# A change to a kernel

A Trainium2 kernel in raw Bass. Each change is traced through the code before it is run; then its result is given, and at the end why.

## The inputs

From the reference program:

~~~python
kernel_name = 'mk_gps_d1_gnn_r8_a39a78'
~~~

The reference program's inputs, by name, type and shape:

~~~text
x: float32 [6250, 256]
src: int32 [100000]
dst: int32 [100000]
L0_gnn_W: float32 [256, 256]
L0_gnn_conv_bias: float32 [256]
L0_gnn_ln_weight: float32 [256]
L0_gnn_ln_bias: float32 [256]
L0_gnn_prelu_a: float32 [1]
L0_mix_t: float32 [4]
L0_mix_w_qkv: float32 [256, 384]
L0_mix_mem_kv: float32 [2, 4, 32, 4]
L0_mix_w_out: float32 [128, 256]
L0_mix_b_out: float32 [256]
L0_mix_g_out: float32 [256]
L0_mix_g_pre: float32 [256]
L0_ffn_gamma: float32 [256]
L0_ffn_beta: float32 [256]
L0_ffn_Wr: float32 [256, 8]
L0_ffn_br: float32 [8]
L0_ffn_W1: float32 [8, 256, 512]
L0_ffn_b1: float32 [8, 512]
L0_ffn_W2: float32 [8, 512, 256]
L0_ffn_b2: float32 [8, 256]
~~~

## The kernel

This version passes the check below. Parts that the changes do not touch are left out, as marked.

~~~python
import concourse.bass as bass
from concourse import mybir
from contextlib import ExitStack
f32, i32, bf16 = mybir.dt.float32, mybir.dt.int32, mybir.dt.bfloat16
ALU, ACT, AX = mybir.AluOpType, mybir.ActivationFunctionType, mybir.AxisListType
P = 128
N, E, D = 6250, 100000, 256
NX, HID, EPS = 8, 512, 1e-5
HEADS, DH, MEM = 4, 32, 4
KC = D // P
HC = HID // P
T = -(-N // P)
TAIL = N - (T - 1) * P
NP = T * P
GC = 4
GE = GC * P
NG = -(-E // GE)
GH = NG // 2
WIN = 96
# ... lines 20 to 22 left out
ACCW = (N // WIN + 1) * WIN + 16
assert ACCW >= N + WIN and NG == 2 * GH and NG == 4 * T and NC % (2 * OHC) == 0 and T % 4 == 1
PADNODE = 8191
SW = -(-N // WIN)
# ... lines 27 to 32 stand in the diff
W1ROW = KC * HID + HC
# ... lines 34 to 41 stand in the diff
        def semaphore(phase, name):
            phase.append(nc.alloc_semaphore(name))
            return phase[-1]
# ... lines 45 to 48 left out
        R2 = sb("R2", [P, KC * NP])
        R3 = sb("R3", [P, KC * ACCW])
        RG = sb("RG", [P, 4 * W1ROW])
# ... lines 52 to 55 left out
        y_all = R2[:, :].rearrange("p (t f) -> p t f", f=D)
        acc = R3[:, :].rearrange("p (k n) -> p k n", k=KC)
        grows = RG[:, 0:16 * D].rearrange("p (s f) -> p s f", f=D)
# ... lines 59 to 61 left out
        idxb = sb("idxb", [P, 2, 16], i32)
# ... lines 63 to 68 left out
        iwin = sb("iwin", [P, P])
        valid = sb("valid", [P, 1])
# ... lines 71 to 102 left out
        slot = sb("slot", [P, 4, D])
        slotb = sb("slotb", [P, 2, D])
# ... lines 105 to 109 left out
        S_t = sb("S_t", [P, 2, GC, WIN])
        ps = [ctx.enter_context(nc.psum_tensor(f"ps{i}", [P, 512], f32)) for i in range(8)]
# ... lines 112 to 116 left out
            def done(self, ins):
                self.n = self.n + 1
                ins.then_inc(self.s, 1)
                self.eng.wait_ge(self.s, self.n)
# ... lines 121 to 127 left out
        dTi = R3[:, 7000:7000 + NC].bitcast(i32)
        hiI = R3[:, 7800:7800 + NC].bitcast(i32)
        loI = R3[:, 8600:8600 + NC].bitcast(i32)
        hiB = R3[:, 9400:9400 + NC // 2].bitcast(bf16)
        loB = R3[:, 9800:9800 + NC // 2].bitcast(bf16)
        iox = RG[:, 0:P * OHC // 2].bitcast(bf16).rearrange("p (j c) -> p j c", c=OHC)
        ohlo = [RG[:, 1000 + 1300 * k:1000 + 1300 * k + P * OHC // 2].bitcast(bf16)
                .rearrange("p (j c) -> p j c", c=OHC) for k in range(2)]
# ... lines 136 to 142 stand in the diff
        LASTG = E - (NG - 1) * GE
        phase = []
# ... lines 145 to 151 stand in the diff
            dv = semaphore(phase, "p_dve_order")
            pl = semaphore(phase, "p_pool_order")
# ... lines 154 to 165 left out
            zt_ps = semaphore(phase, "p_zT_psum")
            zt_ok = semaphore(phase, "p_zT_copied")
# ... lines 168 to 188 stand in the diff
                        sp.dma_start(table[bass.ds((i * UN + u) * P, P), :], slot[:, u, :]).then_inc(tw[u], 16)
                sp.wait_ge(z_ok, T)
# ... lines 191 to 197 stand in the diff
                    (wqkv[:, :, :], a_wqkv.rearrange("(k p) n -> p k n", p=P)),
                    (gw[:, :, :], a_gw.rearrange("(k p) n -> p k n", p=P)),
# ... lines 200 to 204 left out
                    (bout[:, :], a_bout.unsqueeze(0).to_broadcast([P, D])),
                    (gout[:, :], a_gout.unsqueeze(0).to_broadcast([P, D])),
                    (cbias[:, :], a_cb.unsqueeze(0).to_broadcast([P, D])),
                    (lnw[:, :], a_lnw.unsqueeze(0).to_broadcast([P, D])),
# ... lines 209 to 238 left out
            def _(pool):
                n = 0
                def step(ins):
                    nonlocal n
                    n += 1
                    ins.then_inc(pl, 1)
                    pool.wait_ge(pl, n)
                step(nc.gpsimd.memset(ident[:, :], 0.0))
                step(nc.gpsimd.affine_select(out=ident[:, :], in_=ident[:, :], compare_op=ALU.not_equal, fill=1.0,
                                             base=0, pattern=[[-1, P]], channel_multiplier=1))
# ... lines 249 to 255 left out
                step(nc.gpsimd.affine_select(out=tri[:, :], in_=ones[:, :], compare_op=ALU.is_gt, fill=0.0,
                                             base=0, pattern=[[1, P]], channel_multiplier=-1))
                step(nc.gpsimd.affine_select(out=valid[:, :], in_=ones[:, 0:1], compare_op=ALU.is_gt, fill=0.0,
                                             base=TAIL, pattern=[[0, 1]], channel_multiplier=-1))
# ... lines 260 to 265 left out
                nc.gpsimd.memset(acc[:, :, N:ACCW], 0.0).then_inc(pl, 1)
                nc.gpsimd.tensor_copy(acc[:, :, 0:N], zT[:, :, 0:N]).then_inc(pl, 1)
                pool.wait_ge(pl, n + 2)
            @block.tensor
            def _(pe):
# ... lines 271 to 294 left out
                nc.tensor.matmul(ps[7][:, 0:T], zeroB, zeroB[:, 0:T], start=False, stop=True).then_inc(deg_ok, 1)
                def flip(t, u):
                    pe.wait_ge(z_ok, t + 1)
                    pe.wait_ge(zt_ok, t + 1)
                    for k in range(KC):
                        last = nc.tensor.transpose(ps[u % 2][:, k * P:(k + 1) * P], slot[:, u, k * P:(k + 1) * P],
                                                   ident[:, :])
                    last.then_inc(zt_ps, 1)
                with nc.tensor.Fori(0, U) as i:
                    for u in range(UN):
                        flip(i * UN + u, u)
# ... lines 306 to 312 stand in the diff
                nc.vector.memset(dstrel[:, NG, :], -1.0)
                nc.vector.memset(zeroB, 0.0).then_inc(oh_ok, 1)
# ... lines 315 to 319 left out
                ch.done(nc.vector.tensor_reduce(cols[h, 0:2], dstf[h, :, :], AX.X, ALU.min))
# ... lines 321 to 347 left out
                with nc.vector.Fori(0, OHB // 2) as i:
                    for k in range(2):
# ... lines 350 to 354 left out
                        nc.vector.tensor_tensor(ohhi[k], hi.to_broadcast([P, T, OHC]), iox[:, 0:T, :],
                                                ALU.is_equal).then_inc(oh_ok, 1)
                for k in range(7):
                    v.wait_ge(x_in[k], 16 * (2 if k == 6 else 1))
# ... lines 359 to 398 left out
                def keep(t, u):
                    v.wait_ge(zt_ps, t + 1)
                    nc.vector.tensor_copy(zT[:, :, bass.ds(t * P, P)],
                                          ps[u % 2][:, 0:D].rearrange("p (k n) -> p k n", k=KC)).then_inc(zt_ok, 1)
# ... lines 403 to 408 left out
                nc.vector.tensor_copy(zT[:, :, (T - 1) * P:T * P],
                                      ps[0][:, 0:D].rearrange("p (k n) -> p k n", k=KC)).then_inc(zt_ok, 1)
# ... lines 411 to 421 left out
        phase = []
        with nc.Block() as block:
            got = [semaphore(phase, f"a_rows{k}") for k in range(16)]
            idx_ok = semaphore(phase, "a_indices")
            turns = semaphore(phase, "a_turns")
# ... lines 427 to 452 left out
            def _(pool):
                flat = srci[:, 0:NG, :].rearrange("p g c -> p (g c)")
                def turn(first, half, count):
                    pool.wait_ge(pe_done, first + 1)
                    nc.gpsimd.tensor_copy(idxb[:, half, :], flat[:, bass.ds(first * 4, 16)]).then_inc(idx_ok, 1)
                    pool.wait_ge(idx_ok, count)
                    pool.sem_inc(turns, 1)
                    for s in range(16):
                        if s % 4 == 0 and s:
                            pool.wait_ge(pe_done, first + (s // 4 + 1))
                            pool.sem_inc(turns, 1)
                        nc.gpsimd.indirect_dma_start(
                            out=grows[:, s, :], out_offset=None, in_=table,
                            in_offset=bass.IndirectOffsetOnAxis(ap=idxb[:, half, s:s + 1], axis=0),
                        ).then_inc(got[s], 16)
                with nc.gpsimd.Fori(0, NG // 8) as i:
                    for half in range(2):
                        turn(i * 8 + 4 * half, half, i * 2 + (half + 1))
                turn(NG - 4, 0, NG // 4)
            @block.tensor
            def _(pe):
                pe.sem_inc(pe_done, 4)
                def aggregate(g, r, turn):
                    pe.wait_ge(s_ok, g + 1)
                    pe.wait_ge(acc_ok, g + 1)
                    for h in range(KC):
                        for c in range(GC):
                            if h == 0:
                                pe.wait_ge(got[4 * r + c], turn * 16 + 16)
# ... lines 482 to 554 left out
            def _(act):
# ... lines 556 to 571 left out
                act.activation(emk, mk[:, :], ACT.Exp, bias=negM).then_inc(mem_ok, 1)
# ... lines 573 to 608 left out
            def _(v):
# ... lines 610 to 614 left out
                def onehots(g, r):
                    v.wait_ge(pe_done, g + 3)
                    nc.vector.tensor_tensor(
                        S_t[:, r % 2, :, :],
                        dstrel[:, bass.ds(g, 1), :].rearrange("p g c -> p (g c)").unsqueeze(2).to_broadcast([P, GC, WIN]),
                        iwin[:, 0:WIN].unsqueeze(1).to_broadcast([P, GC, WIN]), ALU.is_equal).then_inc(s_ok, 1)
# ... lines 621 to 683 left out
                def query_norm(t, u, link):
                    v.wait_ge(q_ev, t + 1)
                    q, top, tot = qsl[:, u, :], small[:, 8:12], small[:, 12:16]
# ... lines 687 to 692 left out
                    nc.vector.tensor_tensor(heads(ksl[:, u, :]), heads(q),
                                            tot.unsqueeze(2).to_broadcast([P, HEADS, DH]), ALU.mult).then_inc(q_n, 1)
# ... lines 695 to 709 left out
        phase = []
        with nc.Block() as block:
            rows_in = [semaphore(phase, f"s_rows{k}") for k in range(GC)]
            idx_ok = semaphore(phase, "s_indices")
            turns = semaphore(phase, "s_turns")
# ... lines 715 to 720 left out
            def _(pool):
                flag = nc.gpsimd.value_load(flag_i[0:1, 0:1], min_val=0, max_val=1)
                with nc.gpsimd.If(flag > 0):
                    with nc.gpsimd.Fori(0, NG) as g:
                        pool.wait_ge(sum_ok, g * SW + 1)
                        nc.gpsimd.tensor_copy(idxb[:, 0, 0:GC], srci[:, bass.ds(g, 1), :].rearrange("p g c -> p (g c)"))\
                            .then_inc(idx_ok, 1)
                        pool.wait_ge(idx_ok, g + 1)
                        pool.sem_inc(turns, 1)
                        for c in range(GC):
                            nc.gpsimd.indirect_dma_start(
                                out=grows[:, c, :], out_offset=None, in_=table,
                                in_offset=bass.IndirectOffsetOnAxis(ap=idxb[:, 0, c:c + 1], axis=0),
                            ).then_inc(rows_in[c], 16)
                        for c in range(GC):
                            pool.wait_ge(rows_in[c], g * 16 + 16)
            @block.tensor
            def _(pe):
                flag = nc.tensor.value_load(flag_i[0:1, 0:1], min_val=0, max_val=1)
                with nc.tensor.If(flag > 0):
                    with nc.tensor.Fori(0, NG) as g:
                        for c in range(GC):
                            pe.wait_ge(rows_in[c], g * 16 + 16)
                        for c in range(GC):
                            pe.wait_ge(rows_in[c], g * 16 + 16)
                        pe.sem_inc(turns, 1)
                        with nc.tensor.Fori(0, SW) as w:
                            pe.wait_ge(hot_ok, g * SW + w + 1)
                            for h in range(KC):
                                for c in range(GC):
                                    last = nc.tensor.matmul(window(2)[:, h, :], grows[:, c, h * P:(h + 1) * P],
                                                            S_t[:, 0, c, :], start=c == 0, stop=c == GC - 1)
                            last.then_inc(prod_ok, 1)
            @block.vector
            def _(v):
                v.sem_inc(sum_ok, 1)
                flag = nc.vector.value_load(flag_i[0:1, 0:1], min_val=0, max_val=1)
                with nc.vector.If(flag > 0):
                    with nc.vector.Fori(0, NG) as g:
# ... lines 760 to 762 left out
                        v.sem_inc(turns, 1)
                        with nc.vector.Fori(0, SW) as w:
                            nc.vector.tensor_tensor(S_t[:, 0, :, :], dcur.unsqueeze(2).to_broadcast([P, GC, WIN]),
                                                    iwin[:, 0:WIN].unsqueeze(1).to_broadcast([P, GC, WIN]),
                                                    ALU.is_equal).then_inc(hot_ok, 1)
# ... lines 768 to 778 left out
        phase = []
        with nc.Block() as block:
# ... lines 781 to 784 left out
            xb_ok = semaphore(phase, "c_x_plus_norm")
# ... lines 786 to 793 left out
            def _(sp):
                def x_tile(t, u, rows=P):
                    sp.wait_ge(res_ok, t + 1)
                    src_ = a_x[bass.ds(t * P, P), :] if rows == P else a_x[(T - 1) * P:N, :]
                    sp.dma_start(grows[0:rows, u, :], src_).then_inc(xs_in[u], 16)
                with nc.sync.Fori(0, U) as i:
                    for u in range(UN):
                        x_tile(i * UN + u, u)
                x_tile(T - 1, 0, TAIL)
            @block.scalar
            def _(act):
                act.wait_ge(root_in, 1)
                act.activation(sa[:, :], sc[:, :], ACT.Sqrt).then_inc(root_ok, 1)
                def tile(t, u, turn):
                    act.wait_ge(pr_ok, t + 1)
                    act.activation(slot[:, u, :].rearrange("p (k n) -> p k n", k=KC), acc[:, :, bass.ds(t * P, P)],
                                   ACT.Copy).then_inc(at_ok, 1)
                    act.wait_ge(xs_in[u], turn * 16 + 16)
                    act.activation(grows[:, u, :], grows[:, u, :], ACT.Identity, scale=x1s[:, bass.ds(t, 1)],
                                   bias=x1b[:, bass.ds(t, 1)]).then_inc(xb_ok, 1)
                with nc.scalar.Fori(0, U) as i:
                    for u in range(UN):
                        tile(i * UN + u, u, i)
                tile(T - 1, 0, U)
                act.wait_ge(root_in, 2)
                act.activation(small[:, 30:31], small[:, 31:32], ACT.Sqrt).then_inc(root_ok, 1)
            @block.tensor
            def _(pe):
                pe.sem_inc(pr_ok, 4)
                def tile(t, u):
                    pe.wait_ge(at_ok, t + 1)
                    pe.wait_ge(y_ok, t + 1)
                    for k in range(KC):
                        last = nc.tensor.matmul(ps[u % 2][:, 0:D], slot[:, u, k * P:(k + 1) * P], gw[:, k, :],
                                                start=k == 0, stop=k == KC - 1)
                    last.then_inc(pr_ok, 1)
                with nc.tensor.Fori(0, U) as i:
                    for u in range(UN):
                        tile(i * UN + u, u)
                tile(T - 1, 0)
                for n in range(2):
                    pe.wait_ge(part, n + 1)
                    nc.tensor.matmul(ps[2][:, n:n + 1], ones[:, :], small[:, 24 + n:25 + n], start=True,
                                     stop=True).then_inc(whole, 1)
            @block.gpsimd
            def _(pool):
                pool.sem_inc(res_ok, 4)
                def tile(t, u):
                    pool.wait_ge(xb_ok, t + 1)
                    pool.wait_ge(on_ok, t + 1)
                    row = o_all[:, bass.ds(t, 1), :].rearrange("p a f -> p (a f)")
                    nc.gpsimd.tensor_tensor(row, row, grows[:, u, :], ALU.add).then_inc(res_ok, 1)
                with nc.gpsimd.Fori(0, U) as i:
                    for u in range(UN):
                        tile(i * UN + u, u)
                tile(T - 1, 0)
            @block.vector
            def _(v):
# ... lines 852 to 916 left out
        L, M1, M2, MM, LA, LB, LC, LD = (lanes(k) for k in range(8))
        rt = R3[:, room + 8 * T * NX:]
        top, sec, w1c, w2c = rt[:, 0:T], rt[:, T:2 * T], x1s, x1b
        r8, eb = rt[:, 2 * T:2 * T + NX], rt[:, 2 * T + NX:2 * T + 2 * NX]
# ... lines 921 to 930 stand in the diff
            y1 = semaphore(phase, "r_scaled")
            y2 = semaphore(phase, "r_shifted")
# ... lines 933 to 940 left out
            n_ok = semaphore(phase, "r_n_ready")
            keep = [semaphore(phase, f"r_n_kept{k}") for k in range(4)]
# ... lines 943 to 946 left out
            ex_in = semaphore(phase, "r_exp_in")
            ex_ok = semaphore(phase, "r_exp_done")
# ... lines 949 to 966 stand in the diff
                def negative(t, u):
                    act.wait_ge(y2, t + 1)
                    act.activation(slotb[:, u % 2, :], slot[:, 2 + u % 2, :], ACT.Relu, scale=-1.0).then_inc(ng_ok, 1)
                with nc.scalar.Fori(0, U) as i:
# ... lines 971 to 977 left out
                def norm(t, u, turn):
                    act.wait_ge(keep[u], turn * 16)
                    act.wait_ge(f_ps, t + 1)
                    act.activation(slot[:, u, :], o_all[:, bass.ds(t, 1), :].rearrange("p a f -> p (a f)"),
                                   ACT.Identity, scale=zs_s[:, bass.ds(t, 1)],
                                   bias=zs_b[:, bass.ds(t, 1)]).then_inc(n_ok, 1)
# ... lines 984 to 987 left out
                norm(T - 1, 0, U)
                act.wait_ge(ex_in, 1)
                act.activation(w2c[:, :], sec, ACT.Exp).then_inc(ex_ok, 1)
            @block.gpsimd
            def _(pool):
                def residual(t, u):
                    pool.wait_ge(y2, t + 1)
                    row = o_all[:, bass.ds(t, 1), :].rearrange("p a f -> p (a f)")
                    nc.gpsimd.tensor_tensor(row, row, slot[:, 2 + u % 2, :], ALU.add).then_inc(xa_ok, 1)
                with nc.gpsimd.Fori(0, U) as i:
# ... lines 998 to 1013 stand in the diff
                    pe.wait_ge(n_ok, t + 1)
                    pe.wait_ge(f_ok, t + 1)
                    for k in range(KC):
                        last = nc.tensor.transpose(ps[u % 2][:, k * P:(k + 1) * P], slot[:, u, k * P:(k + 1) * P],
                                                   ident[:, :])
                    last.then_inc(f_ps, 1)
                def logits(t, u):
                    pe.wait_ge(f_ok, t + 3)
                    pe.wait_ge(l_ok, t + 1)
                    for k in range(KC):
                        last = nc.tensor.matmul(ps[2 + u % 2][:, 0:NX], uT[u % 2][:, k * P:(k + 1) * P], wr[:, k, :],
# ... lines 1025 to 1027 left out
                with nc.tensor.Fori(0, U) as i:
                    for u in range(UN):
                        flip(i * UN + (u + 1), (u + 1) % UN)
                        logits(i * UN + u, u)
                logits(T - 1, 0)
                pe.wait_ge(hot, 1)
# ... lines 1034 to 1041 stand in the diff
                def scale_shift(t, u):
                    nc.vector.tensor_tensor(slot[:, u % 2, :], y_all[:, bass.ds(t, 1), :].rearrange("p a f -> p (a f)"),
                                            aw, ALU.mult).then_inc(y1, 1)
                    v.wait_ge(y1, t + 1)
                    if not (isinstance(t, int) and t < 2):
                        v.wait_ge(xa_ok, t - 1)
                    nc.vector.tensor_tensor(slot[:, 2 + u % 2, :], slot[:, u % 2, :], bw, ALU.add).then_inc(y2, 1)
                def finish(t, u):
# ... lines 1050 to 1052 left out
                    nc.vector.scalar_tensor_tensor(row, slotb[:, u % 2, :], a1, row, ALU.mult, ALU.add).then_inc(x_ok, 1)
# ... lines 1054 to 1089 left out
                def widen(t, u):
                    v.wait_ge(f_ps, t + 5)
                    for k in range(KC):
                        last = nc.vector.tensor_scalar(uT[u % 2][:, k * P:(k + 1) * P], ps[u % 2][:, k * P:(k + 1) * P],
                                                       gamma[:, k:k + 1], beta[:, k:k + 1], ALU.mult, ALU.add)
                    last.then_inc(f_ok, 1)
                def collect(t, u):
                    v.wait_ge(l_ps, t + 1)
                    nc.vector.tensor_tensor(L[:, bass.ds(t, 1), :].rearrange("p a f -> p (a f)"),
                                            ps[2 + u % 2][:, 0:NX], brr[:, :], ALU.add).then_inc(l_ok, 1)
# ... lines 1100 to 1138 left out
                ch.done(nc.vector.tensor_scalar(mask[:, 0:T], iwin[:, 0:T], float(P), None, ALU.mult))
                ev = LD.rearrange("p t e -> p (t e)").rearrange("p (e t) -> p e t", e=NX)
                ch.done(nc.vector.tensor_tensor(ev, cnt.unsqueeze(2).to_broadcast([P, NX, T]),
                                                mask[:, 0:T].unsqueeze(1).to_broadcast([P, NX, T]), ALU.is_gt))
                ch.done(nc.vector.tensor_reduce(tl, ev, AX.X, ALU.add))
                ch.done(nc.vector.tensor_copy(cumt, tl))
                for e in range(1, NX):
                    ch.done(nc.vector.tensor_tensor(cumt[:, e:e + 1], cumt[:, e:e + 1], cumt[:, e - 1:e], ALU.add))
                ch.done(nc.vector.tensor_tensor(eb, cumt, tl, ALU.subtract))
                ch.done(nc.vector.tensor_scalar(eb, eb, float(P), None, ALU.mult))
# ... lines 1149 to 1165 stand in the diff
        yr = R2[:, 4 * D:8 * D].rearrange("p (s f) -> p s f", s=4)
        ur = R2[:, 8 * D:10 * D].rearrange("p (s k n) -> p s k n", s=2, k=KC)
        hr = R2[:, 10 * D:10 * D + 2 * HID].rearrange("p (s h n) -> p s h n", s=2, h=HC)
        b2s = R2[:, 16 * D:16 * D + NX * D].rearrange("p (e f) -> p e f", e=NX)
        phase = []
        with nc.Block() as block:
            b2_in = semaphore(phase, "e_b2_in")
            x_in = [semaphore(phase, f"e_x{k}") for k in range(4)]
            w_in = [semaphore(phase, f"e_w{k}") for k in range(4)]
            xt_ps = semaphore(phase, "e_xT_psum")
            u_ok = semaphore(phase, "e_xT_ready")
            h_ps = semaphore(phase, "e_h_psum")
            h_ok = semaphore(phase, "e_gelu")
# ... lines 1179 to 1184 stand in the diff
            def _(sp):
                sp.dma_start(R2[:, 16 * D:16 * D + NX * D], a_b2.unsqueeze(0).to_broadcast([P, NX * D])).then_inc(b2_in, 16)
# ... lines 1187 to 1193 stand in the diff
                with nc.sync.Fori(0, LOOPS) as i:
                    for u in range(4):
# ... lines 1196 to 1202 stand in the diff
                pe.sem_inc(u_ok, 2)
                pe.sem_inc(y_ps, 2)
                def flip(t, s, turn):
                    pe.wait_ge(x_in[s], turn * 16 + 16)
                    pe.wait_ge(u_ok, t + 1)
                    for k in range(KC):
                        last = nc.tensor.transpose(psX[s % 2][:, k * P:(k + 1) * P], xr[:, s, k * P:(k + 1) * P],
                                                   ident[:, :])
                    last.then_inc(xt_ps, 1)
                def hidden(t, s, turn):
                    pe.wait_ge(w_in[s], turn * 16 + 16)
                    pe.wait_ge(u_ok, t + 3)
# ... lines 1215 to 1221 left out
                def rows(t, s):
# ... lines 1223 to 1240 left out
            def _(act):
                act.sem_inc(h_ok, 4)
                def gelu(t, s):
                    act.wait_ge(h_ps, t + 1)
                    act.wait_ge(y_ps, t + 1)
                    for h in range(HC):
                        last = act.activation(hr[:, s % 2, h, :], psH[s % 2][:, h * P:(h + 1) * P], ACT.Gelu,
                                              bias=w1r[:, s, KC * HID + h:KC * HID + h + 1])
                    last.then_inc(h_ok, 1)
                gelu(0, 0)
                with nc.scalar.Fori(0, LOOPS) as i:
                    for u in range(4):
                        gelu(i * 4 + (u + 1), (u + 1) % 4)
            @block.vector
            def _(v):
                v.sem_inc(y_ok, 2)
                def widen(t, s):
                    v.wait_ge(xt_ps, t + 1)
                    for k in range(KC):
                        last = nc.vector.tensor_scalar(ur[:, s % 2, k, :], psX[s % 2][:, k * P:(k + 1) * P],
                                                       gamma[:, k:k + 1], beta[:, k:k + 1], ALU.mult, ALU.add)
                    last.then_inc(u_ok, 1)
# ... lines 1263 to 1352 stand in the diff
    import numpy as np
    import concourse.bacc as bacc
# ... lines 1355 to 1378 left out
~~~

## The check

Each version is built for the chip and then run in the instruction-level simulator with its race detector on. The run must end, and the outputs must be finite and agree with the reference within bounds. A version can fail by a data race, a semaphore race, a deadlock, NaN or inf, wrong values, a read of memory that it has not written, or a refusal by the build. The simulator fills memory that was never written with NaN and refuses most reads of bytes that still belong to an earlier tile.

## Change 1, to the kernel above

~~~diff
--- before.py
+++ after.py
@@ -27,6 +27,8 @@
 NTILE = (2 * N + NX * (P - 1)) // P
 NSTEP = NTILE + 1
 assert (NTILE - 1) % 4 == 0
+IB = 7
+assert 2 * T == 14 * IB
 UN = 4
 U = T // UN
 KVW = 257
@@ -34,8 +36,7 @@
 def build(nc, a_x, a_src, a_dst, a_gw, a_cb, a_lnw, a_lnb, a_pre, a_wqkv, a_mk, a_mv, a_wout, a_bout,
           a_gout, a_gpre, a_gamma, a_beta, a_wr, a_br, a_w1, a_w2, a_b2, a_out):
     table = nc.dram_tensor("table", (N, D), f32, kind="Internal").ap()
-    tokens = nc.dram_tensor("tokens", (NSTEP * P, D), f32, kind="Internal").ap()
-    results = nc.dram_tensor("results", (NTILE * P, D), f32, kind="Internal").ap()
+    results = nc.dram_tensor("results", (2 * N + NTILE * P, D), f32, kind="Internal").ap()
     with ExitStack() as ctx:
         def sb(name, shape, dt=f32):
             return ctx.enter_context(nc.sbuf_tensor(name, shape, dt))
@@ -136,7 +137,6 @@
         ohhi = [RG[:, 1900 + 1300 * k:1900 + 1300 * k + T * OHC // 2].bitcast(bf16)
                 .rearrange("p (j c) -> p j c", c=OHC) for k in range(2)]
         zeroB = slotb[:, 0, 0:P // 2].bitcast(bf16)
-        zero_t = RG[:, 3600:3600 + D]
         iwin_i = slotb[:, 1, 0:P].bitcast(i32)
         cols = sb("cols", [P, 8])
         FULL = GH * GE
@@ -145,7 +145,6 @@
         with nc.Block() as block:
             pads = semaphore(phase, "p_pads")
             e_in = semaphore(phase, "p_edges_in")
-            zeroed = semaphore(phase, "p_zeroed")
             x_in = [semaphore(phase, f"p_x_in{k}") for k in range(7)]
             w_in = semaphore(phase, "p_weights_in")
             const = semaphore(phase, "p_const")
@@ -168,21 +167,19 @@
             tw = [semaphore(phase, f"p_table{k}") for k in range(4)]
             @block.sync
             def _(sp):
-                sp.wait_ge(pads, 3)
+                sp.wait_ge(pads, 2)
                 for src_, dst_ in ((a_dst, dst_ld), (a_src, src_ld)):
                     sp.dma_start(dst_[0:GH, 0, :], src_[0:FULL].rearrange("(p e) -> p e", e=GE)).then_inc(e_in, 16)
                     sp.dma_start(dst_[0:GH - 1, 1, :],
                                  src_[FULL:2 * FULL - GE].rearrange("(p e) -> p e", e=GE)).then_inc(e_in, 16)
                     sp.dma_start(dst_[GH - 1:GH, 1, 0:LASTG],
                                  src_[2 * FULL - GE:E].rearrange("(p e) -> p e", p=1)).then_inc(e_in, 16)
-                sp.wait_ge(pads, 4)
+                sp.wait_ge(pads, 3)
                 for k in range(7):
                     lo, hi = 7 * k, min(7 * k + 7, T - 1)
                     sp.dma_start(x_all[:, lo:hi, :],
                                  a_x[lo * P:hi * P, :].rearrange("(t p) f -> p t f", p=P)).then_inc(x_in[k], 16)
                 sp.dma_start(x_all[0:TAIL, T - 1, :], a_x[(T - 1) * P:N, :]).then_inc(x_in[6], 16)
-                sp.dma_start(tokens.rearrange("(t p) f -> p t f", p=P),
-                             zero_t.unsqueeze(1).to_broadcast([P, NSTEP, D])).then_inc(zeroed, 16)
                 with nc.sync.Fori(0, U) as i:
                     for u in range(UN):
                         sp.wait_ge(z_ok, i * UN + (u + 1))
@@ -191,7 +188,6 @@
                 sp.dma_start(table[(T - 1) * P:N, :], slot[0:TAIL, 0, :]).then_inc(tw[0], 16)
                 for u in range(UN):
                     sp.wait_ge(tw[u], 16 * (U + (1 if u == 0 else 0)))
-                sp.wait_ge(zeroed, 16)
             @block.scalar
             def _(act):
                 for d_, s_ in (
@@ -306,7 +302,6 @@
                 flip(T - 1, 0)
             @block.vector
             def _(v):
-                nc.vector.memset(zero_t, 0.0).then_inc(pads, 1)
                 nc.vector.memset(dst_ld[:, 1, :], PADNODE).then_inc(pads, 1)
                 nc.vector.memset(src_ld[:, 1, :], 0).then_inc(pads, 1)
                 nc.vector.memset(x_all[:, T - 1, :], 0.0).then_inc(pads, 1)
@@ -921,10 +916,22 @@
         tl, cumt = rt[:, 2 * T + 2 * NX:2 * T + 3 * NX], rt[:, 2 * T + 3 * NX:2 * T + 4 * NX]
         cnt = rt[:, 2 * T + 5 * NX:2 * T + 6 * NX]
         mask, eidf = (rt[:, 160 + 128 * k:160 + 128 * k + NSTEP] for k in range(2))
-        ints = S_t[:, :, :, :].rearrange("p s c w -> p (s c w)").bitcast(i32)
-        pos = ints[:, 0:2 * T].rearrange("p (t k) -> p t k", k=2)
-        eid_i = ints[0:1, 128:128 + NSTEP]
+        flat = S_t[:, :, :, :].rearrange("p s c w -> p (s c w)")
+        ints = flat.bitcast(i32)
+        gat, sct, eid_i = ints[:, 0:NTILE], ints[:, NTILE:2 * NTILE], ints[0:1, 2 * NTILE:2 * NTILE + NSTEP]
+        tag_i, dump_i = ints[:, 320:320 + 2 * T], ints[:, 320 + 2 * T:320 + 2 * T + NTILE]
+        tag = flat[:, 530:530 + 2 * T]
+        dump = flat[:, 640:640 + NTILE]
+        posf, hif, lof = (rt[:, 500 + 100 * k:500 + 100 * k + 2 * T] for k in range(3))
+        pos_i, part_i = (rt[:, 800 + 100 * k:800 + 100 * k + 2 * T].bitcast(i32) for k in range(2))
+        pad = rt[:, 1000:1000 + NTILE]
+        held = rt[:, 1110:1110 + NTILE]
+        held_i = rt[:, 1220:1220 + NTILE].bitcast(i32)
+        lo1 = [R2[:, n * IB * P:(n + 1) * IB * P].rearrange("p (c j) -> p c j", c=IB) for n in range(2)]
+        hi1 = [R2[:, 2 * IB * P + n * IB * NTILE:2 * IB * P + (n + 1) * IB * NTILE]
+               .rearrange("p (c j) -> p c j", c=IB) for n in range(2)]
         uT = [grows[:, 4 + k, :] for k in range(2)]
+        zero_c = grows[:, 6, 0:P]
         phase = []
         with nc.Block() as block:
             w2_in = semaphore(phase, "r_w2_in")
@@ -949,18 +956,25 @@
             hot = semaphore(phase, "r_choices")
             rank = semaphore(phase, "r_ranks_psum")
             placed = semaphore(phase, "r_places")
-            sent = semaphore(phase, "r_sent")
+            pl = semaphore(phase, "r_pool_order")
+            tags = semaphore(phase, "r_tags")
+            pl_hot = semaphore(phase, "r_place_onehots")
+            pl_tag = semaphore(phase, "r_place_onehots_tagged")
+            pl_free = semaphore(phase, "r_place_onehots_free")
+            inv_ok = semaphore(phase, "r_inverse_psum")
             @block.sync
             def _(sp):
                 sp.dma_start(R3[:, 0:room], a_w2).then_inc(w2_in, 16)
                 def keep_tile(t, u):
                     sp.wait_ge(n_ok, t + 1)
-                    sp.dma_start(y_all[:, bass.ds(t, 1), :].rearrange("p a f -> p (a f)"), slot[:, u, :])\
-                        .then_inc(keep[u], 16)
+                    sp.dma_start(table[bass.ds(t * P, P), :], slot[:, u, :]).then_inc(keep[u], 16)
                 with nc.sync.Fori(0, U) as i:
                     for u in range(UN):
                         keep_tile(i * UN + u, u)
-                keep_tile(T - 1, 0)
+                sp.wait_ge(n_ok, T)
+                sp.dma_start(table[(T - 1) * P:N, :], slot[0:TAIL, 0, :]).then_inc(keep[0], 16)
+                for u in range(UN):
+                    sp.wait_ge(keep[u], 16 * (U + (1 if u == 0 else 0)))
                 sp.wait_ge(w2_in, 16)
             @block.scalar
             def _(act):
@@ -998,16 +1012,18 @@
                     for u in range(UN):
                         residual(i * UN + u, u)
                 residual(T - 1, 0)
-                for u in range(UN):
-                    pool.wait_ge(keep[u], 16 * (U + (1 if u == 0 else 0)))
-                pool.wait_ge(placed, 1)
-                for t in range(T):
-                    rows = P if t < T - 1 else TAIL
-                    for k in range(2):
-                        nc.gpsimd.indirect_dma_start(
-                            out=tokens, out_offset=bass.IndirectOffsetOnAxis(ap=pos[0:rows, t, k:k + 1], axis=0),
-                            in_=y_all[0:rows, t, :], in_offset=None).then_inc(sent, 16)
-                pool.wait_ge(sent, 16 * 2 * T)
+                nc.gpsimd.iota(tag_i, pattern=[[2 * P, T], [1, 2]], base=1, channel_multiplier=2).then_inc(pl, 1)
+                nc.gpsimd.iota(dump_i, pattern=[[P, NTILE]], base=2 * N + 1, channel_multiplier=1).then_inc(pl, 1)
+                pool.wait_ge(pl, 2)
+                nc.gpsimd.tensor_copy(tag, tag_i).then_inc(tags, 1)
+                nc.gpsimd.tensor_copy(dump, dump_i).then_inc(tags, 1)
+                pool.wait_ge(tags, 2)
+                with nc.gpsimd.Fori(0, T // IB) as i:
+                    for n in range(2):
+                        m = i * 2 + n
+                        pool.wait_ge(pl_hot, m + 1)
+                        nc.gpsimd.tensor_tensor(hi1[n], hi1[n], tag[:, bass.ds(m * IB, IB)].unsqueeze(2)
+                                                .to_broadcast([P, IB, NTILE]), ALU.mult).then_inc(pl_tag, 1)
             @block.tensor
             def _(pe):
                 def flip(t, u):
@@ -1034,8 +1050,20 @@
                 nc.tensor.matmul(ps[4][:, 0:T * NX], tri[:, :], MM.rearrange("p t e -> p (t e)"), start=True, stop=True)
                 nc.tensor.matmul(ps[5][:, 0:T * NX], ones[:, :], MM.rearrange("p t e -> p (t e)"), start=True,
                                  stop=True).then_inc(rank, 1)
+                pe.sem_inc(pl_free, 2)
+                nc.tensor.matmul(ps[6][:, 0:NTILE], zero_c, zero_c[:, 0:NTILE], start=True, stop=False)
+                with nc.tensor.Fori(0, T // IB) as i:
+                    for n in range(2):
+                        pe.wait_ge(pl_tag, i * 2 + (n + 1))
+                        for c in range(IB):
+                            last = nc.tensor.matmul(ps[6][:, 0:NTILE], lo1[n][:, c, :], hi1[n][:, c, :],
+                                                    start=False, stop=False)
+                        last.then_inc(pl_free, 1)
+                nc.tensor.matmul(ps[6][:, 0:NTILE], zero_c, zero_c[:, 0:NTILE], start=False,
+                                 stop=True).then_inc(inv_ok, 1)
             @block.vector
             def _(v):
+                nc.vector.memset(zero_c, 0.0)
                 v.sem_inc(x_ok, 2)
                 v.sem_inc(f_ok, 2)
                 v.sem_inc(l_ok, 2)
@@ -1149,17 +1177,43 @@
                 ch.done(nc.vector.tensor_tensor(LC, a, total, ALU.subtract))
                 ch.done(nc.vector.tensor_tensor(LC, LC, within, ALU.add))
                 ch.done(nc.vector.tensor_tensor(LC, LC, eb.unsqueeze(1).to_broadcast(shape), ALU.add))
+                pk = posf.rearrange("p (t k) -> p t k", k=2)
                 for k, m in ((0, M1), (1, M2)):
                     ch.done(nc.vector.tensor_tensor(LD, LC, m, ALU.mult))
-                    ch.done(nc.vector.tensor_reduce(top, LD, AX.X, ALU.add))
-                    ch.done(nc.vector.tensor_copy(pos[:, :, k], top))
-                v.sem_inc(placed, 1)
+                    ch.done(nc.vector.tensor_reduce(pk[:, :, k], LD, AX.X, ALU.add))
+                ch.done(nc.vector.tensor_copy(pos_i, posf))
+                ch.done(nc.vector.tensor_scalar(part_i, pos_i, 7, None, ALU.arith_shift_right))
+                ch.done(nc.vector.tensor_copy(hif, part_i))
+                ch.done(nc.vector.tensor_scalar(part_i, pos_i, P - 1, None, ALU.bitwise_and))
+                ch.done(nc.vector.tensor_copy(lof, part_i))
+                late = hif[:, 2 * T - 2:2 * T]
+                ch.done(nc.vector.tensor_scalar(late, late, 1.0, valid[:, :], ALU.add, ALU.mult))
+                ch.done(nc.vector.tensor_scalar(late, late, -1.0, None, ALU.add))
+                with nc.vector.Fori(0, T // IB) as i:
+                    for n in range(2):
+                        m = i * 2 + n
+                        v.wait_ge(pl_free, m + 1)
+                        nc.vector.tensor_tensor(hi1[n], hif[:, bass.ds(m * IB, IB)].unsqueeze(2)
+                                                .to_broadcast([P, IB, NTILE]), iwin[:, 0:NTILE].unsqueeze(1)
+                                                .to_broadcast([P, IB, NTILE]), ALU.is_equal)
+                        nc.vector.tensor_tensor(lo1[n], lof[:, bass.ds(m * IB, IB)].unsqueeze(2)
+                                                .to_broadcast([P, IB, P]), iwin[:, :].unsqueeze(1)
+                                                .to_broadcast([P, IB, P]), ALU.is_equal).then_inc(pl_hot, 1)
                 steps = iwin[:, 0:NSTEP]
                 ch.done(nc.vector.memset(eidf, 0.0))
                 for e in range(NX - 1):
                     ch.done(nc.vector.tensor_scalar(mask, steps, cumt[:, e:e + 1], None, ALU.is_ge))
                     ch.done(nc.vector.tensor_tensor(eidf, eidf, mask, ALU.add))
-                ch.done(nc.vector.tensor_copy(eid_i[0:1, :], eidf[0:1, :]))
+                ch.done(nc.vector.tensor_copy(eid_i, eidf[0:1, :]))
+                v.wait_ge(inv_ok, 1)
+                ch.done(nc.vector.tensor_copy(held, ps[6][:, 0:NTILE]))
+                ch.done(nc.vector.tensor_scalar(pad, held, 0.5, None, ALU.is_lt))
+                ch.done(nc.vector.tensor_tensor(pad, pad, dump, ALU.mult))
+                ch.done(nc.vector.scalar_tensor_tensor(pad, held, -1.0, pad, ALU.add, ALU.add))
+                ch.done(nc.vector.tensor_copy(sct, pad))
+                ch.done(nc.vector.tensor_scalar(held, held, -1.0, 0.0, ALU.add, ALU.max))
+                ch.done(nc.vector.tensor_copy(held_i, held))
+                ch.done(nc.vector.tensor_scalar(gat, held_i, 1, None, ALU.arith_shift_right))
         over(phase)
         w1r = RG[:, :].rearrange("p (s f) -> p s f", s=4)
         xr = R2[:, 0:4 * D].rearrange("p (s f) -> p s f", s=4)
@@ -1179,6 +1233,8 @@
             y_ps = semaphore(phase, "e_y_psum")
             y_ok = semaphore(phase, "e_y_ready")
             y_out = [semaphore(phase, f"e_y_stored{k}") for k in range(4)]
+            idx_ok = semaphore(phase, "e_indices")
+            turns = semaphore(phase, "e_turns")
             psX, psH, psY = [ps[0], ps[1]], [ps[2], ps[3]], [ps[4], ps[5]]
             LOOPS = (NTILE - 1) // 4
             @block.sync
@@ -1187,7 +1243,6 @@
                 def fetch(t, s):
                     e = nc.sync.value_load(eid_i[0:1, bass.ds(t, 1)], min_val=0, max_val=NX - 1)
                     sp.wait_ge(h_ok, t + 1)
-                    sp.dma_start(xr[:, s, :], tokens[bass.ds(t * P, P), :]).then_inc(x_in[s], 16)
                     sp.dma_start(w1r[:, s, :], a_w1[bass.ds(e, 1), :, :].rearrange("a p f -> (a p) f")).then_inc(w_in[s], 16)
                 fetch(0, 0)
                 fetch(1, 1)
@@ -1196,7 +1251,6 @@
                         fetch(i * 4 + (u + 2), (u + 2) % 4)
                 sp.wait_ge(b2_in, 16)
                 for s in range(4):
-                    sp.wait_ge(x_in[s], 16 * (LOOPS + (1 if s < 2 else 0)))
                     sp.wait_ge(w_in[s], 16 * (LOOPS + (1 if s < 2 else 0)))
             @block.tensor
             def _(pe):
@@ -1263,90 +1317,105 @@
                 def bias(t, s, turn):
                     e = nc.vector.value_load(eid_i[0:1, bass.ds(t, 1)], min_val=0, max_val=NX - 1)
                     v.wait_ge(y_ps, t + 3)
-                    v.wait_ge(y_out[s], turn * 16)
+                    if not (isinstance(turn, int) and turn == 0):
+                        v.wait_ge(y_out[s], turn * 16)
                     nc.vector.tensor_tensor(yr[:, s, :], psY[s % 2][:, 0:D],
                                             b2s[:, bass.ds(e, 1), :].rearrange("p a f -> p (a f)"),
                                             ALU.add).then_inc(y_ok, 1)
                 widen(0, 0)
                 widen(1, 1)
                 v.wait_ge(b2_in, 16)
-                with nc.vector.Fori(0, LOOPS) as i:
+                for t in range(4):
+                    widen(t + 2, (t + 2) % 4)
+                    bias(t, t, 0)
+                with nc.vector.Fori(1, LOOPS) as i:
                     for u in range(4):
                         widen(i * 4 + (u + 2), (u + 2) % 4)
                         bias(i * 4 + u, u, i)
                 bias(NTILE - 1, 0, LOOPS)
             @block.gpsimd
             def _(pool):
-                def store(t, s, turn):
+                def gather(t, s):
+                    pool.wait_ge(u_ok, t - 1)
+                    nc.gpsimd.tensor_copy(idxb[:, 0, s:s + 1], gat[:, bass.ds(t, 1)]).then_inc(idx_ok, 1)
+                    pool.wait_ge(idx_ok, t * 2 - 6)
+                    pool.sem_inc(turns, 1)
+                    rows_in(s)
+                def rows_in(s):
+                    nc.gpsimd.indirect_dma_start(
+                        out=xr[:, s, :], out_offset=None, in_=table,
+                        in_offset=bass.IndirectOffsetOnAxis(ap=idxb[:, 0, s:s + 1], axis=0)).then_inc(x_in[s], 16)
+                def scatter(t, s, behind=0):
                     pool.wait_ge(y_ok, t + 3)
-                    nc.gpsimd.dma_start(results[bass.ds(t * P, P), :], yr[:, s, :]).then_inc(y_out[s], 16)
-                with nc.gpsimd.Fori(0, LOOPS) as i:
+                    nc.gpsimd.tensor_copy(idxb[:, 1, s:s + 1], sct[:, bass.ds(t, 1)]).then_inc(idx_ok, 1)
+                    pool.wait_ge(idx_ok, t * 2 + (3 - behind))
+                    pool.sem_inc(turns, 1)
+                    nc.gpsimd.indirect_dma_start(
+                        out=results, out_offset=bass.IndirectOffsetOnAxis(ap=idxb[:, 1, s:s + 1], axis=0),
+                        in_=yr[:, s, :], in_offset=None).then_inc(y_out[s], 16)
+                nc.gpsimd.tensor_copy(idxb[:, 0, 0:4], gat[:, 0:4]).then_inc(idx_ok, 1)
+                pool.wait_ge(idx_ok, 1)
+                for s in range(4):
+                    rows_in(s)
+                with nc.gpsimd.Fori(0, LOOPS - 1) as i:
                     for u in range(4):
-                        store(i * 4 + u, u, i)
-                store(NTILE - 1, 0, LOOPS)
+                        gather(i * 4 + (u + 4), u)
+                        scatter(i * 4 + u, u)
+                gather(NTILE - 1, 0)
+                pool.wait_ge(u_ok, NTILE - 1)
+                rows_in(1)
+                for n in range(5):
+                    scatter(NTILE - 5 + n, n % 4, n)
                 for s in range(4):
                     pool.wait_ge(y_out[s], 16 * (LOOPS + (1 if s == 0 else 0)))
         over(phase)
+        RS = 8
+        pairs = RG[:, 0:RS * 2 * D].rearrange("p (s f) -> p s f", s=RS)
+        assert T % RS == 1
         phase = []
         with nc.Block() as block:
-            got = [semaphore(phase, f"o_rows{k}") for k in range(8)]
-            idx_ok = semaphore(phase, "o_indices")
-            turns = semaphore(phase, "o_turns")
+            got = [semaphore(phase, f"o_rows{k}") for k in range(RS)]
             mid = semaphore(phase, "o_first_added")
             ok = semaphore(phase, "o_ready")
-            stored = [semaphore(phase, f"o_stored{k}") for k in range(4)]
-            @block.gpsimd
-            def _(pool):
-                def gather(t, u, col, turn, n=P):
-                    pool.wait_ge(ok, t + 1)
-                    pool.sem_inc(turns, 1)
-                    for k in range(2):
-                        nc.gpsimd.indirect_dma_start(
-                            out=grows[0:n, 2 * u + k, :], out_offset=None, in_=results,
-                            in_offset=bass.IndirectOffsetOnAxis(ap=idxb[0:n, u // 2, col + k:col + k + 1], axis=0),
-                        ).then_inc(got[2 * u + k], 16)
-                def indices(t, half, turn, n=2):
-                    for s in range(4):
-                        pool.wait_ge(got[4 * half + s], turn * 16)
-                    nc.gpsimd.tensor_copy(idxb[:, half, 0:2 * n], pos[:, bass.ds(t, n), :].rearrange("p t k -> p (t k)"))\
-                        .then_inc(idx_ok, 1)
-                    pool.wait_ge(idx_ok, turn * 2 + (half + 1))
-                with nc.gpsimd.Fori(0, U) as i:
-                    for half in range(2):
-                        indices(i * UN + 2 * half, half, i)
-                        for w in range(2):
-                            u = 2 * half + w
-                            gather(i * UN + u, u, 2 * w, i)
-                indices(T - 1, 0, U, 1)
-                gather(T - 1, 0, 0, U, TAIL)
+            stored = [semaphore(phase, f"o_stored{k}") for k in range(RS)]
+            @block.sync
+            def _(sp):
+                def load(t, s, n=P):
+                    sp.dma_start(pairs[0:n, s, :], results[bass.ds(t * (2 * P), 2 * n), :]
+                                 .rearrange("(p k) f -> p (k f)", k=2)).then_inc(got[s], 16)
+                for s in range(RS):
+                    load(s, s)
+                with nc.sync.Fori(1, T // RS) as i:
+                    for s in range(RS):
+                        sp.wait_ge(stored[s], i * 16)
+                        load(i * RS + s, s)
+                sp.wait_ge(stored[0], T // RS * 16)
+                load(T - 1, 0, TAIL)
             @block.vector
             def _(v):
-                v.sem_inc(ok, 4)
-                def combine(t, u, turn, n=P):
-                    for k in range(2):
-                        v.wait_ge(got[2 * u + k], turn * 16 + 16)
-                    v.wait_ge(stored[u], turn * 16)
+                def combine(t, s, turn, n=P):
+                    v.wait_ge(got[s], turn * 16 + 16)
                     x1 = o_all[0:n, bass.ds(t, 1), :].rearrange("p a f -> p (a f)")
-                    nc.vector.scalar_tensor_tensor(slotb[0:n, u % 2, :], grows[0:n, 2 * u, :], w1c[0:n, bass.ds(t, 1)],
+                    nc.vector.scalar_tensor_tensor(slotb[0:n, s % 2, :], pairs[0:n, s, 0:D], w1c[0:n, bass.ds(t, 1)],
                                                    x1, ALU.mult, ALU.add).then_inc(mid, 1)
                     v.wait_ge(mid, t + 1)
-                    nc.vector.scalar_tensor_tensor(slot[0:n, u, :], grows[0:n, 2 * u + 1, :],
-                                                   w2c[0:n, bass.ds(t, 1)], slotb[0:n, u % 2, :], ALU.mult,
+                    nc.vector.scalar_tensor_tensor(pairs[0:n, s, 0:D], pairs[0:n, s, D:2 * D],
+                                                   w2c[0:n, bass.ds(t, 1)], slotb[0:n, s % 2, :], ALU.mult,
                                                    ALU.add).then_inc(ok, 1)
-                with nc.vector.Fori(0, U) as i:
-                    for u in range(UN):
-                        combine(i * UN + u, u, i)
-                combine(T - 1, 0, U, TAIL)
-            @block.sync
-            def _(sp):
-                with nc.sync.Fori(0, U) as i:
-                    for u in range(UN):
-                        sp.wait_ge(ok, i * UN + (u + 5))
-                        sp.dma_start(a_out[bass.ds((i * UN + u) * P, P), :], slot[:, u, :]).then_inc(stored[u], 16)
-                sp.wait_ge(ok, T + 4)
-                sp.dma_start(a_out[(T - 1) * P:N, :], slot[0:TAIL, 0, :]).then_inc(stored[0], 16)
-                for u in range(UN):
-                    sp.wait_ge(stored[u], 16 * (U + (1 if u == 0 else 0)))
+                with nc.vector.Fori(0, T // RS) as i:
+                    for s in range(RS):
+                        combine(i * RS + s, s, i)
+                combine(T - 1, 0, T // RS, TAIL)
+            @block.scalar
+            def _(act):
+                with nc.scalar.Fori(0, T // RS) as i:
+                    for s in range(RS):
+                        act.wait_ge(ok, i * RS + (s + 1))
+                        act.dma_start(a_out[bass.ds((i * RS + s) * P, P), :], pairs[:, s, 0:D]).then_inc(stored[s], 16)
+                act.wait_ge(ok, T)
+                act.dma_start(a_out[(T - 1) * P:N, :], pairs[0:TAIL, 0, 0:D]).then_inc(stored[0], 16)
+                for s in range(RS):
+                    act.wait_ge(stored[s], 16 * (T // RS + (1 if s == 0 else 0)))
 def kernel(x, src, dst, L0_gnn_W, L0_gnn_conv_bias, L0_gnn_ln_weight, L0_gnn_ln_bias, L0_gnn_prelu_a, L0_mix_t,
            L0_mix_w_qkv, L0_mix_mem_kv, L0_mix_w_out, L0_mix_b_out, L0_mix_g_out, L0_mix_g_pre, L0_ffn_gamma,
            L0_ffn_beta, L0_ffn_Wr, L0_ffn_br, L0_ffn_W1, L0_ffn_b1, L0_ffn_W2, L0_ffn_b2):
~~~

### Trace

1. Hunks in order.
   - IB = 7 is added with an assert. `tokens` goes; `results` grows to 2N + NTILE*P rows.
   - Phase p: `zero_t` and `zeroed` go, and the `pads` thresholds drop by one.
   - Router names: `gat/sct/eid_i/tag/dump` in S_t, `posf…held_i` in rt, `lo1/hi1` in R2, `zero_c` in grows slot 6.
   - Router SP: n is stored to `table` through `keep[u]`. Router Pool: iotas, tags, and an in-place multiply of `hi1`. Router PE: accumulation in ps[6]. Router DVE: position split, one-hots, inverse.
   - Phase e: SP loses the token load, DVE peels four trips, and Pool gathers from `table` and scatters to `results` (`idx_ok`, `turns`, idxb).
   - Phase o is rewritten: SP loads pairs, DVE combines, ACT stores; eight RG slots.

2. Constants: T = 49, TAIL = 106, NTILE = 13516//128 = 105, NSTEP = 106, U = 12, LOOPS = 26. 2T = 98 = 14*7 holds, and T % 8 = 1 holds.

3. Phase p: do the lower counts fit? The vector memsets now run dst_ld (1), src_ld (2), x_all (3). SP waits 2 before the edge loads and 3 before x. Uses of `pads` in omitted lines are not visible. `zeroed` loses its increment and its wait together.

4. Do the buffers overlap?
   - S_t has 2*4*96 = 768 words: gat 0–105, sct 105–210, eid 210–316, tag_i 320–418, dump_i 418–523, tag 530–628, dump 640–745. All are disjoint and inside.
   - R3 is 2*6352 = 12704 words. `room` is not printed; a_w2 fills it, and NX*HC*D = 8192 makes rt start at 11328 with 1376 words. held_i ends at 1325. mask is 160–266, eidf 288–394, posf 500–598, hif 600–698, lof 700–798, pos_i 800–898, part_i 900–998, pad 1000–1105, held 1110–1215. All are disjoint.
   - lo1 takes R2 0–1792 and hi1 1792–3262, inside 12544. y_all lies there, and its printed reader is DVE `scale_shift`, whose read DVE itself waits for with `v.wait_ge(y1, t + 1)`. The SP store no longer writes R2.

5. `table` is rewritten in the router. Could an old gather still read it? PE waits on every `got` or `rows_in` before using rows, and the blocks end in between. Row bounds: tiles 0–47 use P rows, and the last uses slot[0:TAIL] into 6144:6250. `norm` reuses slot u only after `keep[u]` reaches turn*16. SP ends on keep[0] = 13*16 and the others on 12*16, so the bytes have landed before phase e.

6. Positions. posf is exact below 2^24; pos_i>>7 gives hif 0–104 and &127 gives lof. The tail rows have columns 96 and 97, where `late` becomes (hif+1)*valid-1 = -1 for p ≥ 106, matching no iwin value. Each op goes through `ch.done`, so no DVE read-after-write is bare. The loop reads hif and lof after those waits.

7. The one-hot ring. pl_free starts at 2.
   - m=0 waits 1 and m=1 waits 2. m=2 waits 3, which needs block 0's last matmul. m=13 waits 14, which needs 12 blocks. Slot reuse is safe.
   - hi1 has no increment of its own; does Pool read it early? lo1 follows on DVE and carries `pl_hot`. The Trainium skill's PSUM page states that the VectorE queue is strict FIFO, and engine-attached updates fire on completion, so the later completion covers the earlier write.
   - Pool multiplies and raises pl_tag; PE waits i*2+n+1. lo1 is ordered for PE through pl_hot and then pl_tag. Pool's operands are all SBUF, so the bar on PSUM does not touch it. The multiply stays on each core's own partitions, and `tag` is ready by `tags >= 2`.

8. ps[6]. The first matmul, start=True, writes zeros over 105 columns and all 128 partitions; 98 matmuls then accumulate and a zero matmul closes the group. `zero_c` is memset at the head of the DVE stream, and PE reads it after `hot`, which the ranking needs from DVE; the line raising `hot` is left out. Printed lines show no other user of grows slot 6 or ps[6] in the router. Each position holds at most one tag, so fp32 sums of one value up to 12500 are what `held` receives. DVE waits `inv_ok` first.

9. Inverse values. tag = 2*(128t+p)+k+1. Filled: pad = 0, so sct = held-1 = 2*token+k, and gat = sct>>1. Empty: held = 0, so sct = 2N+128t+p and gat = 0. The largest sct is 12500+13439 = 25939, below 25940 rows. Indices within one scatter are unique, as the skill's DMA page requires. dump reaches DVE through tags, pl_tag and inv_ok.

10. Phase e gathers. u_ok starts at 2, so widen(t) makes it t+3. gather(4) waits 3, so widen(0) is done and slot 0 is free; gather(104) waits 103, so widen(100) is done; the extra tile 105 waits 104, so widen(101) is done. x_in[1] is raised for t = 1, 5…101, 105: 27, as flips through 105 need. x_in[0] also gets 27. Its filler tile reuses a valid index in idxb[:,0,1].

11. idx_ok counts: the first copy gives 1. gather(4) gives 2 and waits 2*4-6 = 2; scatter(0) gives 3 and waits 3; gather(5) gives 4 and waits 4. After 25 trips the count is 201; gather(104) gives 202 and waits 202. The tail scatters give 203, 204, 205, 206, 207, against 200+3, 202+2, 204+1, 206+0, 208-1. All agree.
   idxb[:,1,s] is overwritten only after y_ok ≥ t+3, hence after bias(t), which waited for scatter(t-4). For t = 0–3 there is no earlier one.

12. A cycle? Pool does gather(t+4), which needs widen(t), then scatter(t), which needs bias(t). DVE does widen(t+2), then bias(t), which needs scatter(t-4). widen(t+2) needs the gather issued just after scatter(t-3), hence bias(t-3), earlier on DVE. At the end, bias(100) waits y_out[0] = 25*16, met by tiles 0–96; bias(104) waits 26*16, met by scatter(100), which needs only bias(100). No cycle. Peeling trip 0 keeps the order, and Fori(1, 26) covers tiles 4–103.

13. Several scatters write `results` at once. Is that unordered overlap? Rows come from distinct positions, so the destinations never share bytes. Pool's final waits are 27*16 and 26*16, which match the 105 scatters.

14. Phase o. pairs use 8*512 = 4096 of RG's 4*1028 = 4112 words. Loads 0–7 need no wait; trip i=1 waits stored = 16, i=5 waits 80, and tile 48 waits 96. Rows 256t onward split as (p k), and the last tile reads 12288–12500, all written by filled positions. combine(t) raises ok to t+1; ACT waits i*8+s+1 and finally 49. stored[0] ends at 7*16 and the others at 6*16. The second op waits `mid` before reading slotb; its output, pairs 0:D, was read only by the first op, already complete.

15. Nothing fails in the printed lines. The riskiest new access is the Pool read of hi1, closed by `.then_inc(pl_hot, 1)` on the later DVE write; next is the reuse of xr, closed by `pool.wait_ge(u_ok, t - 1)`. Residual doubt lies in left-out users of grows slot 6 and ps[6], and in build rules for iota shapes. The forecast is a pass.

Verdict before the run: it passes the check (chance of passing: 82 in 100).

### Result

The version passed the check.

## Why change 1 passed

A near version deadlocked:

~~~text
DeadlockException: Deadlock detected!
simulate(): machine quiescent with 8 timeline(s) still parked — deadlock:
  The program has branches, so an instruction said to be still to come may never run.
  Core 0: PE is stuck at I-4644 (EventSemaphore, just before kernel.py:1263): e_x1 (Sem102) is 416 and must be >= 432. Everything found on this core that adds to it has run; PL I-5124 (DMACopy, kernel.py:1345) is the last in program order.
[cut]
~~~

From that version to this one:

~~~diff
--- before.py
+++ after.py
@@ -1363,4 +1363,6 @@
                         scatter(i * 4 + u, u)
                 gather(NTILE - 1, 0)
+                pool.wait_ge(u_ok, NTILE - 1)
+                rows_in(1)
                 for n in range(5):
                     scatter(NTILE - 5 + n, n % 4, n)
~~~

It holds because Pool issues one gather more than there are real tiles. PE's `flip` waits `pe.wait_ge(x_in[s], turn * 16 + 16)`, and the flips evidently run to an extra tile 105 in slot 1 (that loop is partly left out). Slot 1 gets tiles 1, 5 … 101: 26 gathers, 26*16 = 416. Flip 105 needs 27*16 = 432.

The old code met this with `fetch`, which loaded both x and weights for every step, the extra one included; the change removes the x load. The two lines that restore it are `pool.wait_ge(u_ok, NTILE - 1)` and `rows_in(1)`. The wait for 104 means widen(101) has run, since `u_ok` starts at 2, so slot 1 is free before it is overwritten. The gather reuses the index still in `idxb[:, 0, 1:2]`; its rows feed only the filler tile.

The near version lacks exactly those two lines, and its message gives the same count: PE is stuck with `e_x1 (Sem102) is 416 and must be >= 432`, and everything that adds to it has run. The rule is the code's own arithmetic, borne out by the message: a wait needs as many increments as its threshold counts.

On a chip. No chip run of this version is shown, and a pass in the simulator leaves that open.

The trace in hindsight. The forecast was right. Step 10 decided it: it counted 27 raises of `x_in[1]`, tile 105 included, and named the filler gather's reuse of an old index. The near version's 416 against 432 confirms that count. Step 15 ranked the `hi1` read and `xr` reuse as riskiest instead of this gather, whose reuse of slot 1 has its own wait, `pool.wait_ge(u_ok, NTILE - 1)`. One detail is false: step 1 says that DVE peels four trips, but `for t in range(4)` before `nc.vector.Fori(1, LOOPS)` peels one trip of four tiles, as step 12 has it; the forecast does not rest on it. Steps 8 and 10 rested partly on left-out lines: the raise of `hot`, and PE's loop in phase e. The pass settles, for the checker, step 15's doubts about grows slot 6, ps[6] and the iota shapes.

To carry over. When a load moves to another engine in a pipeline that runs one filler step past the real tiles, count the increments per slot against the consumer's last wait, filler step included.
